# Graph layer: edge messages summed per node, GRU update, residual LayerNorm

A Trainium2 kernel in raw Bass, and a series of changes to it. Each change is traced through the code, then its result is given.

Pool gathers source rows of `x` into the `xg` ring, and the tensor engine multiplies them by one-hot matrices that the vector engine builds, so that rows are summed per destination. Low-numbered, high-degree nodes take a dense path through `psb` and `psf` into `den`; the other nodes are added group by group into `ring` on the vector engine. Each block of up to 256 nodes then passes through the stages `hh` to `ln`, which form the message, the GRU gates, the residual and the normalised rows in `yo`, and `sp` stores them. On the fast path the tensor, vector and scalar engines follow the order of `ITEMS`, and counting semaphores with cumulative values order the engines against each other. A flag computed beforehand selects a slow general path when the assumptions on the edge order do not hold.

## The inputs

The reference program's inputs, by name, type and shape:

~~~text
x: float32 [12500, 128]
src: int32 [200000]
dst: int32 [200000]
edge_type_9: int32 [200000]
L0_gnn_W_msg: float32 [128, 128]
L0_gnn_b_msg: float32 [128]
L0_gnn_edge_embed: float32 [9, 128]
L0_gnn_W_ih: float32 [384, 128]
L0_gnn_W_hh: float32 [384, 128]
L0_gnn_b_ih: float32 [384]
L0_gnn_b_hh: float32 [384]
~~~

## The kernel

This version passes the check below. Parts that the changes do not touch are left out, as marked.

~~~python
import math
import concourse.bass as bass
from concourse import mybir
from contextlib import ExitStack
N, H, E, NT = 12500, 128, 200000, 9
P = 128
G = 4
TILES = 1564
ND = 3328
BN = 256
FB = 128
RUN = 16
NQ = ND // FB
CB0 = ND // BN
MOST = 4
HI = 98
HC = NT + HI
TAIL = N - (HI - 1) * P
SPREAD = math.sqrt(E * math.sqrt(ND / N) * (1 - math.sqrt(ND / N)))
T0 = int((E * math.sqrt(ND / N) - 4.5 * SPREAD) // (G * P)) * G
TC = int((E * math.sqrt(ND / N) + 4.5 * SPREAD) // P) + 2
NG = TILES - T0
GROUPS = NG // G
EP = TILES * P
W = 96
NB = 3
RING = 17
OB = 4
KB = 3 * OB
ROUNDS = TILES // RING
GP = 256
R = 4 * BN
NBLK = (N + BN - 1) // BN
ACC = N + 100
DUMP = N
TW = (G - 1) * NT + P + 1
EPS = 1e-5
MARGIN = 100.0
PARTS = 49
XU = 4
UNITS = -(-HI // XU)
PRE = UNITS + 2
LEAD = 4
REST = 4
AHEAD = 3
SWITCH = 22
FIRST = 4
STEPS = (3, 4)
SHIFT = 3
TURN_AT = (15, 18)
XS = 3 * HI * H // 2
BW = HC * FB // 2
F32 = mybir.dt.float32
BF16 = mybir.dt.bfloat16
F16 = mybir.dt.float16
I32 = mybir.dt.int32
U16 = mybir.dt.uint16
ALU = mybir.AluOpType
ACT = mybir.ActivationFunctionType
AX = mybir.AxisListType.X
ET = mybir.EngineType
def place(rank):
    return N * (rank / E) ** 2
def width(g):
    r = min(E, T0 * P + 512 * (g + 1))
    nodes = 512 * 2.0 * N * r / (E * E)
    return min(W, 4 * math.ceil((nodes + 7.0 * math.sqrt(512.0) * nodes / 512 + 4) / 4))
def tiles_for(n, m):
    mean = E * (math.sqrt((n + m) / N) - math.sqrt(n / N))
    return math.ceil((mean + 5.5 * math.sqrt(mean) + 1) / P)
def windows_of(run):
    out, n = [], run * RUN
    while n < (run + 1) * RUN:
        m = max([1] + [k for k in range(2, MOST + 1) if n % RUN + k <= RUN and tiles_for(n, k) == 1])
        out.append((n, m, tiles_for(n, m)))
        n += m
    return out
def even_blocks():
    work = {r: sum(t for _, _, t in windows_of(r)) for r in range(ND // RUN)}
    blocks = [[] for _ in range(NQ)]
    for r in sorted(work, key=lambda r: -work[r]):
        room = [b for b in blocks if len(b) < FB // RUN]
        min(room, key=lambda b: sum(work[k] for k in b)).append(r)
    blocks.sort(key=lambda b: sum(work[k] for k in b))
    return [r for b in blocks[:1] + blocks[:0:-1] for r in b]
RUNS = even_blocks()
NODES = [r * RUN + k for r in RUNS for k in range(RUN)]
PLACE = {n: i for i, n in enumerate(NODES)}
DS = [(n, m, k, tiles) for r in RUNS for n, m, tiles in windows_of(r) for k in range(tiles)]
SLOTS_N = len(DS)
J = -(-SLOTS_N // P)
PIECES = [(0, 4), (4, 8), (8, J)]
TURNS = [(a, min(a + 4, J)) for a in range(0, J, 4)]
BANKS = ND // MOST
def pieces(e):
    n, m, _, _ = DS[e]
    out, d = [], 0
    while d < m:
        b, held = divmod(PLACE[n] + d, MOST)
        w = min(m - d, MOST - held)
        out.append((b, held, d, w))
        d += w
    return out
BANK_LAST = {b: e for e in range(SLOTS_N) for b, _, _, _ in pieces(e)}
def slot_table():
    thr = [float(n) for n, _, _, _ in DS] + [0.0] * (J * P - SLOTS_N)
    off = [float(P * k) for _, _, k, _ in DS] + [0.0] * (J * P - SLOTS_N)
    end = [float(n + m) if k == t - 1 else -1.0 for n, m, k, t in DS] + [-1.0] * (J * P - SLOTS_N)
    keys = [n * HC for n in thr]
    return [[t[j * P + p] for t in (thr, off, end, keys) for j in range(J)] for p in range(P)]
STAGES = ("hh", "ms", "ih", "rz", "t2", "th", "yt", "turn", "bn", "sd", "ln")
SLOTS = (("hh", "ms"), ("ih", "rz"), ("t2", "th", "zero"), ("yt",), (), (), (), ("turn",), ("bn",), ("sd", "ln"))
# ... lines 113 to 132 left out
    def pick(g, top):
        if first and added >= 2 * (first[0] + 1):
            return first.pop(0)
        if main and (g >= GROUPS or top - MARGIN >= BN * (main[0] + 1)):
            return main.pop(0)
        return None
# ... lines 139 to 191 left out
ITEMS, LB, UB, LATE = schedule()
WG = [width(g) for g in range(GROUPS)]
ORDER = [it[2] for it in ITEMS if it[0] == "hh"]
POS = {b: i for i, b in enumerate(ORDER)}
STORES = [BN // RUN if b < CB0 else 1 for b in ORDER]
def stored(i):
    return 16 * sum(STORES[:i + 1])
def updates_before():
    n, start, out = 0, 0, {}
    for it in ITEMS:
        if it[0] in ("G", "end"):
            start = n
        if it[0] == "hh":
            out[("sums", it[1])] = start
        out[it] = n
        if it[0] == "wrap":
            start = n + 2
        n += {"GA": 1, "zero": 1, "wrap": 2}.get(it[0], 0)
    return out
BEFORE = updates_before()
def wing(i, slow):
    return 0 if slow or i < LATE else (i - LATE + 1) % 2
def before(i, slow):
    j = i - 1
    while j >= 0 and wing(j, slow) != wing(i, slow):
        j -= 1
    return j + 1
def loaded(i, slow):
    return sum(wing(j, slow) == wing(i, slow) for j in range(i + 1))
def gnn_kernel(nc, x, xT, srcT, dstT, typT, dstG, dstC, dstS, dstB, rec, srcA, typA, dstE, low, table,
               wmT, bmsg, emb, wihT, whhT, bih, bhh, out):
    ctx = ExitStack()
    with ctx:
        def sb(name, shape, dt=F32):
            return ctx.enter_context(nc.sbuf_tensor(name, shape, dt))
        def pb(name, shape):
            return ctx.enter_context(nc.psum_tensor(name, shape, F32))
        def sem(name):
            return ctx.enter_context(nc.semaphore(name))
# ... lines 231 to 241 left out
        def early(n):
            at[0] += n
            assert at[0] <= BW
            return bw[0][:, at[0] - n:at[0]]
# ... lines 246 to 273 left out
        tohb = sb("tohb", [P, AHEAD, TW], BF16)
        ohk = sb("ohk", [P, KB, MOST * HC], BF16)
        junk = ohk[:, :, :].rearrange("p k n -> p (k n)")
        chk = junk[0:1, 0:6 * GROUPS].bitcast(F32)
        ohl = sb("ohl", [P, KB, P], BF16)
        head = ohl[:, :, :].rearrange("p k n -> p (k n)").bitcast(F32)
        tab = head[:, 0:4 * J]
        thr, off, end, keys = (tab[:, k * J:(k + 1) * J] for k in range(4))
        cnt1, cnt2, blkI, recP = (head[:, k * J:(k + 1) * J] for k in range(4, 8))
        blkI, recP = blkI.bitcast(I32), recP.bitcast(I32)
        badc = head[:, 8 * J:9 * J + 1]
        bmb = head[0:NT, 2 * H:3 * H]
        sel = sb("sel", [P, NT - 1 + P], BF16)
        tohs = sb("tohs", [P, NT])
        spare = sb("spare", [P, 1])
        mm = sb("mm", [P, 2, 2])
        wm = sb("wm", [P, H])
        em = sb("em", [NT, H])
        wih = sb("wih", [P, 3 * H])
        whh = sb("whh", [P, 3 * H])
        bi = sb("bi", [P, 3])
        bh = sb("bh", [P, 3])
        bs = sb("bs", [P, 2])
        eps = sb("eps", [P, 1])
        xb = sb("xb", [P, BN])
        xbs = [xb[:, :], mem[:, 5 * BN:6 * BN]]
        arena = sb("arena", [P, 8 * BN])
        x1 = arena[:, :].rearrange("p (c n) -> p c n", c=4)
        temps = [arena[:, 0:5 * BN], mem[:, 0:5 * BN]]
        rzs = [a[:, 0:2 * BN].rearrange("p (a n) -> p a n", a=2) for a in temps]
        tns = [a[:, 2 * BN:4 * BN].rearrange("p (a n) -> p a n", a=2) for a in temps]
        yTs = [a[:, 4 * BN:5 * BN] for a in temps]
        yo = arena[:, 5 * BN:6 * BN].rearrange("p (s h) -> p s h", s=2)
        den = arena[:, 6 * BN:8 * BN].rearrange("p (a n) -> p a n", a=2)
        st = sb("st", [P, 2, 6])
        mv = sb("mv", [P, 2, 2])
        rs = sb("rs", [P, 2])
        sd = sb("sd", [P, 2])
        x_d = nc.dram_tensor("x_split", (N, 3 * H), BF16, kind="Internal").ap()
        g_d = nc.dram_tensor("g_scratch", (2 * GP,), F32, kind="Internal").ap()
        psb = pb("psb", [P, NB, 512])
        psf = pb("psf", [P, 2, 512])
        psg = pb("psg", [P, 512])
        pA = pb("pA", [P, 512])
        pB = pb("pB", [P, 512])
        xbank = [pA[:, :], pB[:, :], psf[:, 0, :], psf[:, 1, :]]
        banks = [(pA[:, :], pB[:, :]), (psb[:, 0, :], psb[:, 1, :])]
        g2 = psg[:, 0:2 * W].rearrange("p (a w) -> p a w", a=2)
        g2s = psg[:, 0:2 * P].rearrange("p (a w) -> p a w", a=2)
        names = ("s_idx s_gl s_dt s_tl s_lb s_w s_io s_id s_d s_mg s_sg s_bg s_fl s_tab s_dc s_so "
                 "s_blk s_ptr s_z s_bad s_sum s_prm s_tm s_te s_cp s_si s_st "
                 "s_used s_oh s_grp s_acc s_ok s_kd s_eb s_fd s_toh s_tr s_sl s_main "
                 "s_pm s_ms s_hh s_pg s_rz s_t2 s_n s_y s_pt s_mv s_sd s_ln s_xc s_p1 s_xe s_p2 s_xl s_xw s_nid s_o").split()
        S = {n: sem(n) for n in names}
        s_g = [sem(f"s_g{i}") for i in range(RING)]
# ... lines 329 to 332 left out
        def xg32(slot):
            return xg[:, slot, 0:2 * H].bitcast(F32)
        def onehots(g):
            w = WG[g]
            f = ohs[:, g % AHEAD, 0:G * w]
            halves = f.bitcast(BF16).rearrange("p (g w k) -> p g w k", g=G, k=2)
            return f.rearrange("p (g w) -> p g w", g=G), halves[:, :, :, 1]
        def unit(u):
            return u * XU, min((u + 1) * XU, HI)
        def size(b):
            n = min(BN, N - b * BN)
            return b * BN, n, n // 2
        def read_flag(engine):
            return nc.values_load(flag[0:1, 0:1], engines=[engine], min_val=0, max_val=100,
                                  skip_runtime_bounds_check_because="a count of violated conditions")
        def store(sp, i):
            n0, n, q = size(ORDER[i])
            sp.wait_ge(S["s_ln"], i + 1)
            if ORDER[i] < CB0:
                for k in range(BN // RUN):
                    n, p = NODES[n0 + k * RUN], k * RUN // 2
                    sp.dma_start(out[n:n + RUN, :].rearrange("(p s) h -> p (s h)", s=2),
                                 yo[p:p + RUN // 2, :, :].rearrange("p s h -> p (s h)")).then_inc(S["s_o"], 16)
            else:
                sp.dma_start(out[n0:n0 + n, :].rearrange("(p s) h -> p (s h)", s=2),
                             yo[0:q, :, :].rearrange("p s h -> p (s h)")).then_inc(S["s_o"], 16)
        block = ctx.enter_context(nc.Block())
        @block.sync
        def _(sp):
            sp.dma_start(coarseI, dstC.partition_broadcast(P)).then_inc(S["s_dc"], 16)
            def load_x(u):
                if u >= 4:
                    sp.wait_ge(S["s_p1"], u - 3)
                h0, h1 = unit(u)
                full = min(h1, HI - 1)
                sp.dma_start(x1[:, u % 4, 0:(full - h0) * H].rearrange("p (h f) -> p h f", f=H),
                             x[h0 * P:full * P, :].rearrange("(h p) f -> p h f", p=P)).then_inc(s_xd[u % 4], 16)
                if full < h1:
                    sp.dma_start(x1[0:TAIL, u % 4, (full - h0) * H:(h1 - h0) * H],
                                 x[full * P:N, :]).then_inc(s_xd[u % 4], 16)
            load_x(0)
            load_x(1)
            sp.dma_start(gI[:, :, :], dstG).then_inc(S["s_gl"], 16)
            load_x(2)
            load_x(3)
            sp.dma_start(typI, typT).then_inc(S["s_tl"], 16)
            sp.dma_start(sortI, dstS).then_inc(S["s_so"], 16)
            sp.dma_start(dstI, dstT).then_inc(S["s_dt"], 16)
            sp.dma_start(lbF, low).then_inc(S["s_lb"], 16)
            for u in range(4, UNITS):
                load_x(u)
            sp.wait_ge(S["s_fl"], 1)
            bad = read_flag(ET.SP)
            def split_out(u):
                h0, h1 = unit(u)
                full = min(h1, HI - 1)
                sp.wait_ge(S["s_xl"], u + 1)
                sp.dma_start(x_d[h0 * P:full * P, :].rearrange("(h p) f -> p h f", p=P),
                             xs[:, h0:full, :, :].rearrange("p h c f -> p h (c f)")).then_inc(S["s_xw"], 16)
                if full < h1:
                    sp.dma_start(x_d[full * P:N, :],
                                 xs[0:TAIL, full, :, :].rearrange("p c f -> p (c f)")).then_inc(S["s_xw"], 16)
            def finish(slow):
                for i, b in enumerate(ORDER):
                    n0, n, q = size(b)
                    w = wing(i, slow)
                    if before(i, slow):
                        sp.wait_ge(S["s_y"], before(i, slow))
                    elif w:
                        sp.wait_ge(S["s_fd"], NQ)
                    sp.dma_start(xbs[w][:, 0:n], xT[:, n0:n0 + n]).then_inc(s_x[w], 16)
                    if i:
                        store(sp, i - 1)
                store(sp, NBLK - 1)
                sp.wait_ge(S["s_o"], stored(NBLK - 1))
            with sp.If(bad == 0):
                for u in range(UNITS):
                    split_out(u)
                finish(False)
            with sp.Else():
                finish(True)
        @block.gpsimd
        def _(pool):
            pool.iota(iota[:, :], [[1, MOST * HC]], base=0, channel_multiplier=0,
                      allow_small_or_imprecise_dtypes=True).then_inc(S["s_io"], 1)
            pool.memset(ident[:, :], 0.0).then_inc(S["s_id"], 1)
            pool.wait_ge(S["s_id"], 1)
            pool.affine_select(out=ident[:, :], in_=ident[:, :], compare_op=ALU.not_equal, fill=1.0,
                               base=0, pattern=[[-1, P]], channel_multiplier=1).then_inc(S["s_id"], 1)
            pool.memset(ring[:, :, :], 0.0).then_inc(S["s_z"], 1)
            pool.memset(tohb[:, :, :], 0.0).then_inc(S["s_z"], 1)
            pool.memset(sel[:, :], 0.0).then_inc(S["s_z"], 1)
            pool.wait_ge(S["s_z"], 3)
            pool.memset(sel[:, NT - 1:NT], 1.0).then_inc(S["s_z"], 1)
            pool.wait_ge(S["s_idx"], 16)
            def gather(p, split, idx=idx):
                if p >= RING:
                    pool.wait_ge(S["s_used"], p - RING + 1)
                pool.indirect_dma_start(
                    out=xg[:, p % RING, :] if split else xg32(p % RING), out_offset=None, in_=x_d if split else x,
                    in_offset=bass.IndirectOffsetOnAxis(ap=idx[:, p:p + 1], axis=0),
                ).then_inc(s_g[p % RING], 16)
            for p in range(FIRST):
                gather(p, False)
            for k, (j0, j1) in enumerate(PIECES):
                pool.wait_ge(S["s_blk"], k + 1)
                for j in range(j0, j1):
                    pool.indirect_dma_start(out=fineI[:, j, :], out_offset=None, in_=dstB,
                                            in_offset=bass.IndirectOffsetOnAxis(ap=blkI[:, j:j + 1], axis=0)
                                            ).then_inc(s_fine[k], 16)
            for k, (j0, j1) in enumerate(PIECES):
                pool.wait_ge(S["s_ptr"], k + 1)
                for j in range(j0, j1):
                    pool.indirect_dma_start(out=recI[:, j, :, :].rearrange("p e c -> p (e c)"), out_offset=None,
                                            in_=rec, in_offset=bass.IndirectOffsetOnAxis(ap=recP[:, j:j + 1], axis=1)
                                            ).then_inc(s_rec[k], 16)
            for p in range(FIRST, SWITCH * G):
                gather(p, False)
            pool.wait_ge(S["s_fl"], 1)
            bad = read_flag(ET.Pool)
            with pool.If(bad == 0):
                pool.wait_ge(S["s_xw"], 16 * (UNITS + 1))
                for p in range(SWITCH * G, NG):
                    gather(p, True)
            with pool.Else():
                pool.wait_ge(S["s_si"], 16)
                for p in range(SWITCH * G, TILES):
                    gather(p, False, slow_idx)
        @block.vector
        def _(v):
            cnt = [0]
            def link(ins):
                cnt[0] += 1
                ins.then_inc(S["s_d"], 1)
                v.wait_ge(S["s_d"], cnt[0])
            def more(ins):
                cnt[0] += 1
                ins.then_inc(S["s_d"], 1)
            def settle():
                v.wait_ge(S["s_d"], cnt[0])
# ... lines 473 to 488 left out
            def pointers(k):
                j0, j1 = PIECES[k]
                v.wait_ge(s_fine[k], 16 * (j1 - j0))
                for j in range(j0, j1):
                    more(v.tensor_scalar(junk[:, 0:P], fineI[:, j, :], thr[:, j:j + 1], None, ALU.is_lt, ALU.add,
                                         accum_out=cnt2[:, j:j + 1]))
                    settle()
                c1, c2 = cnt1[:, j0:j1], cnt2[:, j0:j1]
                link(v.scalar_tensor_tensor(out=c2, in0=c1, scalar=float(P), in1=c2, op0=ALU.mult, op1=ALU.add))
                link(v.tensor_tensor(c2, c2, off[:, j0:j1], ALU.add))
                v.tensor_scalar(recP[:, j0:j1], c2, 3.0, None, ALU.mult).then_inc(S["s_ptr"], 1)
            def dense_keys(k):
                j0, j1 = PIECES[k]
                srcs, dsts, typs = (recI[:, j0:j1, :, c] for c in range(3))
                high = hiI[:, j0:j1, :]
                low7, key0, kind0, base = (pre[:, c, j0:j1, :] for c in range(4))
                more(v.tensor_scalar(high, srcs, 7, None, ALU.arith_shift_right))
                more(v.scalar_tensor_tensor(out=base, in0=dsts, scalar=float(HC),
                                            in1=keys[:, j0:j1].unsqueeze(2).to_broadcast([P, j1 - j0, P]),
                                            op0=ALU.mult, op1=ALU.subtract))
                more(v.tensor_scalar(kind0, typs, 0.0, float(NT - 1), ALU.max, ALU.min))
                settle()
                more(v.scalar_tensor_tensor(out=low7, in0=high, scalar=float(-P), in1=srcs, op0=ALU.mult, op1=ALU.add))
                more(v.tensor_scalar(base, base, float(HC * (MOST + 1)), float(NT), ALU.min, ALU.add))
                settle()
                more(v.tensor_tensor(key0, base, high, ALU.add))
                v.tensor_tensor(kind0, kind0, base, ALU.add).then_inc(S["s_prm"], 1)
            pointers(0)
            v.wait_ge(S["s_gl"], 16)
            v.tensor_reduce(mm[:, 0, :], gI, AX, ALU.min)
            v.tensor_reduce(mm[:, 1, :], gI, AX, ALU.max).then_inc(S["s_mg"], 1)
            pointers(1)
            v.wait_ge(S["s_tl"], 16)
# ... lines 522 to 531 left out
            v.wait_ge(S["s_bg"], 16)
            link(v.tensor_scalar(gm[:, 0, 0:GROUPS], gm[:, 0, 0:GROUPS], float(ND), None, ALU.max))
            link(v.tensor_tensor(rel[:, :, :], dstI.rearrange("p (g t) -> p g t", t=G),
                                 gm[:, 0, 0:GROUPS].unsqueeze(2).to_broadcast([P, GROUPS, G]), ALU.subtract))
# ... lines 536 to 539 left out
            def part(t, k, n):
                return t[:, k * GROUPS:k * GROUPS + n]
# ... lines 542 to 549 left out
            over = chk[:, 0:GROUPS]
            fold = 1 << ((N - ND) // R).bit_length() - 1
            while fold:
                link(v.tensor_scalar(over, g0, float(ND + fold * R), float(fold * R), ALU.is_ge, ALU.mult))
                link(v.tensor_tensor(g0, g0, over, ALU.subtract))
                fold //= 2
            more(v.tensor_scalar(gbI[:, :], g0, float(ND), None, ALU.subtract))
            v.wait_ge(S["s_w"], 16 * 7)
            more(v.tensor_tensor(em[:, :], em[:, :], bmb, ALU.add))
            link(v.tensor_tensor(bs[:, :], bi[:, 0:2], bh[:, 0:2], ALU.add))
            link(v.tensor_scalar(bs[:, 1:2], bs[:, 1:2], -1.0, None, ALU.mult))
            v.wait_ge(s_rec[2], 16 * (PIECES[2][1] - PIECES[2][0]))
            v.tensor_tensor(badc[:, 0:J], recI[:, :, P - 1, 1], end, ALU.is_lt).then_inc(S["s_bad"], 1)
            v.wait_ge(S["s_sum"], 1)
            link(v.tensor_reduce(vi[:, 3:4], psg[0:1, 2 * P:2 * P + J + 1], AX, ALU.add))
            link(v.tensor_reduce(vi[:, 4:5], vi[:, 0:4], AX, ALU.add))
            v.tensor_scalar(flag[:, :], vi[:, 4:5], 100.0, None, ALU.min).then_inc(S["s_fl"], 1)
            dense_keys(2)
            v.wait_ge(S["s_io"], 1)
            v.wait_ge(S["s_z"], 4)
            v.wait_ge(S["s_fl"], 1)
            bad = read_flag(ET.DVE)
            def final(kind, i, b, slow, seen):
                n0, n, q = size(b)
                k = wing(i, slow)
                pA, pB = banks[k]
                r = rzs[k][:, :, 0:n]
                yT = yTs[k]
                o = (n0 - ND) % R
                t = tns[k][:, :, 0:n]
                xx = xbs[k][:, 0:n]
                if kind == "t2":
                    v.wait_ge(S["s_rz"], 2 * i + 2)
                    v.wait_ge(S["s_pg"], i + 1)
                    link(v.scalar_tensor_tensor(out=t[:, 0, :], in0=pB[:, 0:n], scalar=bh[:, 2:3],
                                                in1=r[:, 0, :], op0=ALU.add, op1=ALU.mult))
                    v.tensor_tensor(t[:, 1, :], t[:, 0, :], pB[:, BN:BN + n], ALU.add).then_inc(S["s_t2"], 1)
                elif kind == "yt":
                    v.wait_ge(S["s_n"], i + 1)
                    link(v.tensor_tensor(t[:, 0, :], xx, t[:, 1, :], ALU.subtract))
                    link(v.tensor_tensor(t[:, 0, :], t[:, 0, :], r[:, 1, :], ALU.mult))
                    v.wait_ge(S["s_pg"], i + 1)
                    v.scalar_tensor_tensor(out=yT[:, 0:n], in0=xx, scalar=2.0, in1=t[:, 0, :],
                                           op0=ALU.mult, op1=ALU.subtract).then_inc(S["s_y"], 1)
                elif kind == "bn":
                    v.wait_ge(S["s_pt"], i + 1)
                    for s in range(2):
                        more(v.bn_stats(st[0:q, s, :], pA[0:q, s * H:(s + 1) * H]))
                    for s in range(2):
                        v.wait_ge(S["s_d"], cnt[0] - 1 + s)
                        ins = v.bn_aggr(mv[0:q, s, :], st[0:q, s, :])
                    ins.then_inc(S["s_mv"], 1)
                elif kind == "ln":
                    v.wait_ge(S["s_sd"], i + 1)
                    if i:
                        v.wait_ge(S["s_o"], stored(i - 1))
                    link(v.reciprocal(rs[0:q, :], sd[0:q, :]))
                    for s in range(2):
                        ins = v.tensor_scalar(yo[0:q, s, :], pA[0:q, s * H:(s + 1) * H],
                                              mv[0:q, s, 0:1], rs[0:q, s:s + 1], ALU.subtract, ALU.mult)
                    ins.then_inc(S["s_ln"], 1)
                    v.wait_ge(S["s_ln"], i + 1)
                elif kind == "zero":
                    v.wait_ge(S["s_pm"], i + 1)
                    v.wait_ge(S["s_acc"], seen)
                    v.memset(ring[:, :, o:o + n], 0.0).then_inc(S["s_acc"], 1)
            linked = cnt[0]
            with v.If(bad == 0):
                settle()
                regs = {}
                def prepare(it):
# ... lines 621 to 631 left out
                    elif it[0] == "B":
# ... lines 633 to 636 left out
                        if a >= KB:
                            v.wait_ge(S["s_kd"], a - KB + len(group))
                        k, m = len(group), max(DS[e][1] for e in group)
                        def pairs(oh, value, w):
                            w = -(-w // 2)
                            return v.tensor_tensor(
                                oh[:, a % KB:a % KB + k, 0:2 * w].rearrange("p k (c t) -> p k c t", t=2),
                                iota[:, 0:2 * w].rearrange("p (c t) -> p c t", t=2).unsqueeze(1)
                                .to_broadcast([P, k, w, 2]),
                                value[:, a:a + k, :].unsqueeze(2).to_broadcast([P, k, w, 2]), ALU.is_equal)
# ... lines 647 to 654 left out
                def load_bases(table, at, k, hi):
                    _, vals = nc.values_load_multi_w_load_instructions(
                        table[0:1, at:at + k], engines=[ET.DVE], min_val=0, max_val=hi,
                        skip_runtime_bounds_check_because="the least destination of a group is a node")
                    return vals
                def consume(it):
                    seen = BEFORE[it]
                    if it[0] == "GA":
# ... lines 663 to 667 left out
                        if seen:
                            v.wait_ge(S["s_acc"], seen)
                        d = ring[:, :, bass.ds(regs[g], WG[g])]
                        v.tensor_tensor(d, d, g2[:, :, 0:WG[g]], ALU.add).then_inc(S["s_acc"], 1)
                    elif it[0] == "wrap":
                        v.wait_ge(S["s_acc"], seen)
                        m = ring[:, :, 0:W]
                        v.tensor_tensor(m, m, ring[:, :, R:R + W], ALU.add).then_inc(S["s_acc"], 1)
                        v.wait_ge(S["s_acc"], seen + 1)
                        v.memset(ring[:, :, R:R + W], 0.0).then_inc(S["s_acc"], 1)
                    elif it[0] in STAGES or it[0] == "zero":
                        final(*it, False, seen)
# ... lines 680 to 692 left out
            with v.Else():
# ... lines 694 to 701 left out
                with v.Fori(0, ROUNDS) as i:
                    for s in range(RING):
# ... lines 704 to 716 left out
                        v.drain().then_inc(S["s_sl"], 1)
                v.drain().then_inc(S["s_main"], 1)
                for i, b in enumerate(ORDER):
                    for s in STAGES:
                        final(s, i, b, True, 0)
        @block.tensor
        def _(pe):
            def split(t):
                if t < UNITS:
                    h0, h1 = unit(t)
                    m = (h1 - h0) * H
                    pe.wait_ge(s_xd[t % 4], 16 * (t // 4 + 1) + (16 if h1 == HI else 0))
                    if t >= 4:
                        pe.wait_ge(S["s_xl"], t - 3)
# ... lines 731 to 733 left out
                    pe.matmul(xbank[t % 4][:, 0:m], nid[:, :], xs[:, h0:h1, 0, :], start=False,
                              stop=True, skip_group_check=True).then_inc(S["s_p1"], 1)
                if 1 <= t <= UNITS:
                    h0, h1 = unit(t - 1)
                    m = (h1 - h0) * H
                    pe.wait_ge(S["s_xe"], t)
                    pe.matmul(xbank[(t - 1) % 4][:, 0:m], nid[:, :], xs[:, h0:h1, 1, :], start=False,
                              stop=True, skip_group_check=True).then_inc(S["s_p2"], 1)
            pe.wait_ge(S["s_id"], 2)
            pe.wait_ge(S["s_nid"], 1)
            def turn(a):
                j0, j1 = TURNS[a]
                pe.wait_ge(S["s_prm"], min(a, len(PIECES) - 1) + 1)
                for c in range(3):
                    i = 3 * a + c
                    if i >= NB:
                        pe.wait_ge(S["s_te"], i - NB + 1)
                    for j in range(j0, j1):
                        ins = pe.matmul(psb[:, i % NB, (j - j0) * P:(j - j0 + 1) * P], pre[:, c, j, :], pid[:, :],
                                        start=True, stop=True, skip_group_check=True)
                    ins.then_inc(S["s_tm"], 1)
            for t in range(PRE):
                split(t)
                if t in TURN_AT:
                    turn(TURN_AT.index(t))
            pe.wait_ge(S["s_bad"], 1)
            pe.matmul(psg[0:1, 2 * P:2 * P + J + 1], one[:, :], badc, start=True, stop=True,
                      skip_group_check=True).then_inc(S["s_sum"], 1)
            for a in range(len(TURN_AT), len(TURNS)):
                turn(a)
            pe.wait_ge(S["s_fl"], 1)
            bad = read_flag(ET.PE)
            def final(kind, i, b, slow, seen):
                n0, n, q = size(b)
                w = wing(i, slow)
                xx = xbs[w][:, 0:n]
                p = before(i, slow)
                pA, pB = banks[w]
                yT = yTs[w]
                if kind == "hh":
                    if slow:
                        pe.wait_ge(S["s_main"], 1)
                    elif b < CB0:
                        pe.wait_ge(S["s_cp"], 2 * b + 2)
                    else:
                        pe.wait_ge(S["s_acc"], seen)
                    o = (n0 - ND) % R
                    sums = den[:, :, 0:n] if b < CB0 else ring[:, :, o:o + n]
                    if slow:
                        sums = whole[:, :, n0:n0 + n]
                    if p:
                        pe.wait_ge(S["s_t2"], p)
                    if i == 0 and not slow:
                        pe.wait_ge(S["s_xl"], UNITS)
                    if w and p == 0:
                        pe.wait_ge(S["s_eb"], BANKS)
                    pe.wait_ge(s_x[w], 16 * loaded(i, slow))
                    pe.matmul(pB[:, 0:n], whh[:, 2 * H:3 * H], xx, start=True, stop=True, skip_group_check=True)
                    parts = [(0, n, sums)]
                    if slow and b < CB0:
                        parts = [(k, RUN, whole[:, :, NODES[n0 + k]:NODES[n0 + k] + RUN]) for k in range(0, n, RUN)]
                    for k, m, sums in parts:
                        pe.matmul(pB[:, BN + k:BN + k + m], wm[:, :], sums[:, 0, :], start=False, stop=False,
                                  skip_group_check=True)
                        ins = pe.matmul(pB[:, BN + k:BN + k + m], em[:, :], sums[0:NT, 1, :], start=False, stop=True,
                                        skip_group_check=True)
                    ins.then_inc(S["s_pm"], 1)
                    if p:
                        pe.wait_ge(S["s_ln"], p)
                    for k in range(2):
                        pe.matmul(pA[:, k * BN:k * BN + n], whh[:, k * H:(k + 1) * H], xx, start=(k == 0),
                                  stop=False, skip_group_check=True)
                elif kind == "ih":
                    pe.wait_ge(S["s_ms"], i + 1)
                    for k, (bank, o) in enumerate(((pA, 0), (pA, BN), (pB, BN))):
                        ins = pe.matmul(bank[:, o:o + n], wih[:, k * H:(k + 1) * H], yT[:, 0:n], start=(k == 2),
                                        stop=True, skip_group_check=True)
                    ins.then_inc(S["s_pg"], 1)
                elif kind == "turn":
                    pe.wait_ge(S["s_y"], i + 1)
                    yv = yT[:, 0:n].rearrange("f (p s) -> f s p", s=2)
                    for s in range(2):
                        ins = pe.transpose(pA[0:q, s * H:(s + 1) * H], yv[:, s, :], ident[:, :])
                    ins.then_inc(S["s_pt"], 1)
            with pe.If(bad == 0):
                pe.wait_ge(S["s_id"], 2)
                for it in ITEMS:
                    if it[0] == "G":
                        g = it[1]
                        w = WG[g]
                        oh, oh16 = onehots(g)
                        pe.wait_ge(S["s_oh"], g + 1)
                        if g:
                            pe.wait_ge(S["s_acc"], BEFORE[("GA", g - 1)] + 1)
                        for j in range(G):
                            p = g * G + j
                            pe.wait_ge(s_g[p % RING], 16 * (p // RING + 1))
                            if g < SWITCH:
                                ins = pe.matmul(g2[:, 0, 0:w], xg32(p % RING), oh[:, j, :], start=(j == 0),
                                                stop=(j == G - 1), skip_group_check=True)
                            else:
                                for c in range(3):
                                    ins = pe.matmul(g2[:, 0, 0:w], xg[:, p % RING, c * H:(c + 1) * H], oh16[:, j, :],
                                                    start=(j == 0 and c == 0), stop=(j == G - 1 and c == 2),
                                                    skip_group_check=True)
                            ins.then_inc(S["s_used"], 1)
                        for j in range(G):
                            ins = pe.matmul(g2[:, 1, 0:w], tohb[:, g % AHEAD, j * NT:j * NT + P], oh16[:, j, :], start=False,
                                            stop=(j == G - 1), skip_group_check=True)
                        ins.then_inc(S["s_grp"], 1)
                    elif it[0] == "B":
                        e = it[1]
                        _, _, k, tiles = DS[e]
                        if e == 0:
                            pe.wait_ge(S["s_te"], 3 * len(TURNS))
                        if e % OB == 0:
                            pe.wait_ge(S["s_ok"], e // OB + 1)
                        for bank, held, d, m in pieces(e):
                            if bank >= NB and held == 0 and k == 0:
                                pe.wait_ge(S["s_eb"], bank - NB + 1)
                            ins = pe.matmul(psb[:, bank % NB, held * HC:(held + m) * HC], ohl[:, e % KB, :],
                                            ohk[:, e % KB, d * HC:(d + m) * HC], start=(k == 0), stop=(k == tiles - 1),
                                            skip_group_check=True)
                        ins.then_inc(S["s_kd"], 1)
                    elif it[0] == "F":
                        _, q, f = it
                        if f == 0:
# ... lines 861 to 863 left out
                            elif q >= 2:
                                pe.wait_ge(S["s_cp"], q - 1)
                        for h in range(HI * f // PARTS, HI * (f + 1) // PARTS):
                            kk = P if h < HI - 1 else TAIL
# ... lines 868 to 893 left out
        def _(act):
            act.dma_start(idx[:, :], srcT).then_inc(S["s_idx"], 16)
            act.dma_start(tab, table).then_inc(S["s_tab"], 16)
            act.dma_start(wm[:, :], wmT).then_inc(S["s_w"], 16)
            act.dma_start(em[:, :], emb).then_inc(S["s_w"], 16)
            act.dma_start(bmb, bmsg.partition_broadcast(NT)).then_inc(S["s_w"], 16)
            act.dma_start(wih[:, :], wihT).then_inc(S["s_w"], 16)
            act.dma_start(whh[:, :], whhT).then_inc(S["s_w"], 16)
            act.dma_start(bi[:, :], bih).then_inc(S["s_w"], 16)
            act.dma_start(bh[:, :], bhh).then_inc(S["s_w"], 16)
            def split(t):
                if t < UNITS:
                    h0, h1 = unit(t)
                    act.wait_ge(s_xd[t % 4], 16 * (t // 4 + 1) + (16 if h1 == HI else 0))
                    act.copy(xs[:, h0:h1, 0, :], x1[:, t % 4, 0:(h1 - h0) * H].rearrange("p (h f) -> p h f", f=H)
                             ).then_inc(S["s_xc"], 1)
                for back, c, done, ready in ((1, 1, "s_xe", "s_p1"), (2, 2, "s_xl", "s_p2")):
                    if back <= t < UNITS + back:
                        h0, h1 = unit(t - back)
                        act.wait_ge(S[ready], t - back + 1)
                        act.copy(xs[:, h0:h1, c, :], xbank[(t - back) % 4][:, 0:(h1 - h0) * H]
                                 .rearrange("p (h f) -> p h f", f=H)).then_inc(S[done], 1)
            def turned(a):
                j0, j1 = TURNS[a]
                cols, n = slice(j0 * P, j1 * P), (j1 - j0) * P
                for c in range(3):
                    i = 3 * a + c
                    act.wait_ge(S["s_tm"], i + 1)
                    if c < 2:
                        act.copy(prm[:, c, cols, :], psb[:, i % NB, 0:n].unsqueeze(2).to_broadcast([P, n, 2])
                                 ).then_inc(S["s_te"], 1)
                    else:
                        act.copy(dtyp[:, cols], psb[:, i % NB, 0:n]).then_inc(S["s_te"], 1)
# ... lines 927 to 939 left out
            bad = read_flag(ET.Activation)
            def final(kind, i, b, slow):
                n0, n, q = size(b)
                w = wing(i, slow)
# ... lines 944 to 946 left out
                if kind == "ms":
# ... lines 948 to 950 left out
                    if w and p == 0:
                        act.wait_ge(S["s_fd"], NQ)
                    act.copy(msg[:, 0:n], pB[:, BN:BN + n]).then_inc(S["s_ms"], 1)
                elif kind == "rz":
                    act.wait_ge(S["s_pg"], i + 1)
                    if p:
                        act.wait_ge(S["s_y"], p)
                    for k in range(2):
                        act.activation(rz[:, k, 0:n], pA[:, k * BN:k * BN + n], ACT.Sigmoid,
                                       bias=bs[:, k:k + 1], scale=1.0 if k == 0 else -1.0).then_inc(S["s_rz"], 1)
                elif kind == "th":
                    act.wait_ge(S["s_t2"], i + 1)
                    act.activation(tn[:, 1, 0:n], tn[:, 1, 0:n], ACT.Tanh, bias=bi[:, 2:3]).then_inc(S["s_n"], 1)
                elif kind == "sd":
                    act.wait_ge(S["s_mv"], i + 1)
                    if i:
                        act.wait_ge(S["s_ln"], i)
                    act.activation(sd[0:q, :], mv[0:q, :, 1], ACT.Sqrt, bias=eps[0:q, 0:1]).then_inc(S["s_sd"], 1)
            with act.If(bad == 0):
                for it in ITEMS:
# ... lines 971 to 982 left out
                    elif it[0] == "C":
# ... lines 984 to 988 left out
                        act.copy(den[0:NT, 1, o:o + FB], psf[0:NT, q % 2, FB:2 * FB])
                        act.copy(den[:, 0, o:o + FB], psf[:, q % 2, 0:FB]).then_inc(S["s_cp"], 1)
                    elif it[0] in STAGES:
                        final(*it, False)
# ... lines 993 to 998 left out
def kernel(x, src, dst, edge_type_9, L0_gnn_W_msg, L0_gnn_b_msg, L0_gnn_edge_embed, L0_gnn_W_ih,
# ... lines 1000 to 1004 left out
    def lay(a):
        return np.ascontiguousarray(a)
    def turned(a, fill):
        a = np.asarray(a)
        return np.concatenate([a[cut:], np.full(EP - E, fill, a.dtype), a[:cut]])
    def by_tile(a, fill):
        return lay(turned(a, fill).reshape(TILES, P).T)
    def repeated(a, n):
        return np.concatenate([a, np.repeat(a[-1:], n - a.shape[0])])
# ... lines 1014 to 1017 left out
    def rows(a, fill, part):
        return lay(turned(a, fill)[part].reshape(-1, P).T)
# ... lines 1020 to 1044 left out
    args = [nc.dram_tensor(f"in_{k}", a.shape, mybir.dt.from_np(a.dtype), kind="ExternalInput").ap()
            for k, a in arrays.items()]
    out = nc.dram_tensor("out_0", (N, H), F32, kind="ExternalOutput").ap()
# ... lines 1048 to 1051 left out
~~~

## The check

Each version is built for the chip and then run in the instruction-level simulator with its race detector on. The run must end, and the outputs must be finite and agree with the reference within bounds. A version can fail by a data race (a PSUM bank conflict among them), a semaphore race, a deadlock, NaN or inf, wrong values, a read of memory that it has not written, or a refusal by the build. The simulator fills memory that was never written with NaN and refuses most reads of bytes that still belong to an earlier tile.

## Change 1, to the kernel above

This one passes the check and is taken as given; some later changes start from it.

~~~diff
--- before.py
+++ after.py
@@ -26,7 +26,7 @@
 NB = 3
 RING = 17
 OB = 4
-KB = 3 * OB
+KB = 2 * OB
 ROUNDS = TILES // RING
 GP = 256
 R = 4 * BN
@@ -295,6 +295,8 @@
         bh = sb("bh", [P, 3])
         bs = sb("bs", [P, 2])
         eps = sb("eps", [P, 1])
+        tr1 = sb("tr1", [P, 128], mybir.dt.float32r)
+        tr2 = sb("tr2", [P, 256], mybir.dt.float32r)
         xb = sb("xb", [P, BN])
         xbs = [xb[:, :], mem[:, 5 * BN:6 * BN]]
         arena = sb("arena", [P, 8 * BN])
@@ -432,6 +434,8 @@
                     out=xg[:, p % RING, :] if split else xg32(p % RING), out_offset=None, in_=x_d if split else x,
                     in_offset=bass.IndirectOffsetOnAxis(ap=idx[:, p:p + 1], axis=0),
                 ).then_inc(s_g[p % RING], 16)
+            pool.memset(tr1[:, :].bitcast(F32), 0.0)
+            pool.memset(tr2[:, :].bitcast(F32), 0.0).then_inc(S["s_io"], 1)
             for p in range(FIRST):
                 gather(p, False)
             for k, (j0, j1) in enumerate(PIECES):
@@ -565,7 +569,7 @@
             link(v.tensor_reduce(vi[:, 4:5], vi[:, 0:4], AX, ALU.add))
             v.tensor_scalar(flag[:, :], vi[:, 4:5], 100.0, None, ALU.min).then_inc(S["s_fl"], 1)
             dense_keys(2)
-            v.wait_ge(S["s_io"], 1)
+            v.wait_ge(S["s_io"], 2)
             v.wait_ge(S["s_z"], 4)
             v.wait_ge(S["s_fl"], 1)
             bad = read_flag(ET.DVE)
@@ -817,6 +821,8 @@
                     ins.then_inc(S["s_pt"], 1)
             with pe.If(bad == 0):
                 pe.wait_ge(S["s_id"], 2)
+                pe.wait_ge(S["s_io"], 2)
+                pe.matmul(pA[:, 0:256], tr1[:, :], tr2[:, 0:256], start=True, stop=True, skip_group_check=True)
                 for it in ITEMS:
                     if it[0] == "G":
                         g = it[1]
~~~

## Change 2, to the kernel above

~~~diff
--- before.py
+++ after.py
@@ -401,9 +401,14 @@
                     elif w:
                         sp.wait_ge(S["s_fd"], NQ)
                     sp.dma_start(xbs[w][:, 0:n], xT[:, n0:n0 + n]).then_inc(s_x[w], 16)
-                    if i:
+                    if i >= LATE + 2:
+                        store(sp, i - 2)
+                    elif 0 < i < LATE:
                         store(sp, i - 1)
-                store(sp, NBLK - 1)
+                    elif i == LATE + 1:
+                        store(sp, LATE - 1)
+                for i in range(max(LATE, NBLK - 2), NBLK):
+                    store(sp, i)
                 sp.wait_ge(S["s_o"], stored(NBLK - 1))
             with sp.If(bad == 0):
                 for u in range(UNITS):
~~~

The change makes `finish` issue the stores of later blocks one load further behind, with a separate case around `LATE` and a closing loop for the remaining blocks. Two things are to be checked: whether every block is stored exactly once and in the order that `stored(i)` counts, and whether each `ln` wait on `s_o` can be met by a store that `sp` reaches without needing that `ln`.

`NBLK` is 49. The branch `0 < i < LATE` stores blocks 0 to `LATE - 2`, `i == LATE` stores none, `i == LATE + 1` stores `LATE - 1`, and `i >= LATE + 2` stores `LATE` to 46. The closing loop stores 47 and 48. For a `LATE` from 1 to 47 each block is stored once in rising order, as `stored(i)` sums them.

`store(sp, k)` waits for `s_ln` at k + 1. On the fast path the load now ahead of it has `before` equal to k + 1, at k = `LATE - 1` and beyond, so it waits for `s_y` at k + 1. `ln` needs `sd`, `sd` needs `bn`, `bn` needs `turn`, and `turn` waits for that same `s_y`, so the store gains no new dependency. With `finish(True)` the load waits for `s_y` at k + 2, and the vector engine runs `yt` of block k + 1 ahead of the `ln` that needs store k.

The earlier load is safe too: the `yt` that its `s_y` counts follows `s_pg`, which comes behind `hh`'s reads of `xx`.

Verdict: it passes the check.

Result: the version passed the check.

## Change 3, to the kernel above

~~~diff
--- before.py
+++ after.py
@@ -771,12 +771,6 @@
                 pA, pB = banks[w]
                 yT = yTs[w]
                 if kind == "hh":
-                    if slow:
-                        pe.wait_ge(S["s_main"], 1)
-                    elif b < CB0:
-                        pe.wait_ge(S["s_cp"], 2 * b + 2)
-                    else:
-                        pe.wait_ge(S["s_acc"], seen)
                     o = (n0 - ND) % R
                     sums = den[:, :, 0:n] if b < CB0 else ring[:, :, o:o + n]
                     if slow:
~~~

The change removes the waits on `s_main`, `s_cp` and `s_acc` at the head of the `hh` stage in the tensor engine's `final`. Two things are to be checked: whether `act`'s copies into `den` are complete before the `wm` and `em` matmuls read them, and whether the vector engine's additions into `ring` are complete before the same matmuls read that buffer.

Item `C` on `act` fills `den` with two copies of `FB` = 128 columns, and the second, into `den[:, 0, o:o + FB]`, adds 1 to `s_cp`. A block has 256 columns, so block b is complete at `s_cp` 2b + 2, the count of the removed wait. For the first block `hh` still waits for `s_xl` at 25 and for `s_x`, which count the split copies and the load of `xT`. The `s_cp` wait in `F` asks for q - 1: 1 at q = 2, and 24 at the last q, 25, while block 12 needs 26. The `wm` matmul therefore reads 256 columns of `den`, inside `arena`, while `act` can still be writing the second 128.

`GA` adds into `ring` on the vector engine and raises `s_acc`. A `G` item waits for the preceding group's addition, but group 191 is the last and has no `G` behind it, so blocks that read its sums lose their direct wait. This is a second risk. `pick` offers block 0 once two `C` items are added, long before group 191, so the unordered read of `den` is met first.

Verdict: it fails with a data race.

Result: the version failed with a data race.

~~~text
RaceCondition: Single-core race (core 0)
READ(arena) without proper synchronization with prior op WRITE(arena) which is Activation instruction #212, but this READ is only synchronized with Activation instructions through #210.
Prior Instruction I-36169 : ACT TensorCopy out=[dt.float32@arena_set+1664:[[2048, 128], [1, 128]]] in=[dt.float32@psf_set+512:[[1024, 128], [1, 128]]]  update:S[s_cp]++1
Current Instruction I-20421 :  PE Matmult out=[dt.float32@pB_set+256:[[512, 128], [1, 256]]] in=[dt.float32@arena_set+1536:[[2048, 128], [1, 256]], dt.float32@wm_set:[[128, 128], [1, 128]]] start_tensor_calc=False stop_tensor_calc=False tile_size=(128, 128) tile_position=(0, 0) 
~~~

## Change 4, on top of change 2

~~~diff
--- before.py
+++ after.py
@@ -776,12 +776,6 @@
                 pA, pB = banks[w]
                 yT = yTs[w]
                 if kind == "hh":
-                    if slow:
-                        pe.wait_ge(S["s_main"], 1)
-                    elif b < CB0:
-                        pe.wait_ge(S["s_cp"], 2 * b + 2)
-                    else:
-                        pe.wait_ge(S["s_acc"], seen)
                     o = (n0 - ND) % R
                     sums = den[:, :, 0:n] if b < CB0 else ring[:, :, o:o + n]
                     if slow:
@@ -803,11 +797,6 @@
                         ins = pe.matmul(pB[:, BN + k:BN + k + m], em[:, :], sums[0:NT, 1, :], start=False, stop=True,
                                         skip_group_check=True)
                     ins.then_inc(S["s_pm"], 1)
-                    if p:
-                        pe.wait_ge(S["s_ln"], p)
-                    for k in range(2):
-                        pe.matmul(pA[:, k * BN:k * BN + n], whh[:, k * H:(k + 1) * H], xx, start=(k == 0),
-                                  stop=False, skip_group_check=True)
                 elif kind == "ih":
                     pe.wait_ge(S["s_ms"], i + 1)
                     for k, (bank, o) in enumerate(((pA, 0), (pA, BN), (pB, BN))):
~~~

The change removes from the `hh` stage the waits on `s_main`, `s_cp` and `s_acc`, the wait on `s_ln`, and the two `whh` matmuls into `pA`. Two things are to be checked: whether the sums in `den`, `ring` or `whole` are complete when the `wm` and `em` matmuls read them, and whether `pA` holds this block's `whh` products when the `wih` matmuls accumulate there.

For b below `CB0` = 13, `sums` is `den[:, :, 0:n]`, a part of `arena` that `act` fills 128 columns at a time, raising `s_cp` by 1 per half. In the version it starts from, `hh` asks for 2b + 2, both halves. Now block 0 reaches its `wm` matmul behind waits on `s_t2` and `s_x`, which count the vector engine's `t2` of the preceding blocks and the `xT` load. An `F` item shows `s_cp` only at q - 1, which is one half at q = 2 and at most 24, while block 12 needs 26. The matmul reads all 256 columns of `sums[:, 0, :]`, and nothing in `hh` orders `act`'s copy of the second half before it: a data race on `arena`. The `ring` and `whole` reads lose their waits in the same lines.

In `pA`, the `ih` matmuls for k = 0 and 1 have `start` false and add where written bits are set. The `whh` products are gone, so they meet older contents, the preceding block's `turn` among them, and the `s_ln` wait that let that block's `ln` finish is gone too. These are further faults. On `pe`, a block's `hh` precedes its `ih`, so within a block `den` is met first.

Verdict: it fails with a data race.

Result: the version failed with a data race.

~~~text
RaceCondition: Single-core race (core 0)
READ(arena) without proper synchronization with prior op WRITE(arena) which is Activation instruction #212, but this READ is only synchronized with Activation instructions through #210.
Prior Instruction I-35878 : ACT TensorCopy out=[dt.float32@arena_set+1664:[[2048, 128], [1, 128]]] in=[dt.float32@psf_set+512:[[1024, 128], [1, 128]]]  update:S[s_cp]++1
Current Instruction I-20413 :  PE Matmult out=[dt.float32@pB_set+256:[[512, 128], [1, 256]]] in=[dt.float32@arena_set+1536:[[2048, 128], [1, 256]], dt.float32@wm_set:[[128, 128], [1, 128]]] start_tensor_calc=False stop_tensor_calc=False tile_size=(128, 128) tile_position=(0, 0) 
~~~

## Change 5, on top of change 1

~~~diff
--- before.py
+++ after.py
@@ -821,7 +821,7 @@
                     ins.then_inc(S["s_pt"], 1)
             with pe.If(bad == 0):
                 pe.wait_ge(S["s_id"], 2)
-                pe.wait_ge(S["s_io"], 2)
+                pe.wait_ge(S["s_w"], 16 * 7)
                 pe.matmul(pA[:, 0:256], tr1[:, :], tr2[:, 0:256], start=True, stop=True, skip_group_check=True)
                 for it in ITEMS:
                     if it[0] == "G":
~~~

The change replaces the tensor engine's wait for `s_io` at 2, ahead of the matmul of `tr1` and `tr2`, with a wait for `s_w` at `16 * 7`. Two things are to be checked: whether both `pool` memsets are ordered before that matmul reads `tr1` and `tr2`, and whether `s_w` reaches `16 * 7` without depending on work behind this wait.

`tr1` and `tr2` are written by two Pool memsets, and the second adds 1 to `s_io`, taking it from 1 to 2. The version it starts from lets `pe` wait for that 2. The new line waits for `s_w`, which seven `act` DMAs raise by 16 each to 112; Pool adds nothing to it. `s_id` at 2 covers Pool only through `affine_select`, and `s_fl` is raised by the vector engine before its own `s_io` wait.

Pool's later `rec` gathers do reach `s_fl`, but "GPSIMD Engine Reference" of the Trainium skill says that a Pool instruction's completion gates what waits on its semaphore and does not hold back the next instruction. The gathers therefore do not stand for the memsets. The matmul reads `tr2`, and `tr1`, unordered with their writes. `hh` later overwrites `pA[:, 0:256]` with `start=(k == 0)`, so a chip's outputs would not carry the value; the unordered read is the fault.

The seven DMAs sit at the head of `act`'s block without waits, and the vector engine needs the same 112 before `s_fl`, so the wait itself passes.

Verdict: it fails with a data race.

Result: the version failed with a data race.

~~~text
RaceCondition: Single-core race (core 0)
READ(tr2) without proper synchronization with prior op WRITE(tr2) which is Pool instruction #14, but this READ is only synchronized with Pool instructions through #11.
Prior Instruction I-961 :  PL Memset out=[dt.float32@tr2_set:[[256, 128], [1, 256]]] mode=Const constant=0  update:S[s_io]++1
Current Instruction I-18730 :  PE Matmult wait:S[s_w]>=112 out=[dt.float32@pA_set:[[512, 128], [1, 256]]] in=[dt.float32r@tr2_set:[[256, 128], [1, 256]], dt.float32r@tr1_set:[[128, 128], [1, 128]]] start_tensor_calc=True stop_tensor_calc=True tile_size=(128, 128) tile_position=(0, 0) 
~~~

## Change 6, on top of change 1

~~~diff
--- before.py
+++ after.py
@@ -569,7 +569,7 @@
             link(v.tensor_reduce(vi[:, 4:5], vi[:, 0:4], AX, ALU.add))
             v.tensor_scalar(flag[:, :], vi[:, 4:5], 100.0, None, ALU.min).then_inc(S["s_fl"], 1)
             dense_keys(2)
-            v.wait_ge(S["s_io"], 2)
+            v.wait_ge(S["s_io"], 1)
             v.wait_ge(S["s_z"], 4)
             v.wait_ge(S["s_fl"], 1)
             bad = read_flag(ET.DVE)
~~~

The change lowers the vector engine's wait on `s_io` from 2 to 1, while the `pool` memset of `tr2` still increments it and the tensor engine still waits for 2. Two things are to be checked: whether `s_io` at 1 guarantees that `iota` is complete for the vector engine, and whether no vector instruction relies on the memsets that the second increment marks.

`pool.iota` is the first instruction of the gpsimd block and adds the first 1 to `s_io`. The memset of `tr2` adds the second. Between them Pool waits for `s_z` at 3, which the memsets of `ring`, `tohb` and `sel` raise. Each Q7 core takes Pool instructions in order, and an instruction completes when all eight cores are done, so `s_z` at 3 means that `iota` has completed too. The memset of `tr2` starts after that, and its increment cannot be the one that brings `s_io` to 1. The vector engine's `pairs` thus reads a complete `iota`.

`tr1` and `tr2` are operands of the one matmul on `pe`, and that engine keeps `pe.wait_ge(S["s_io"], 2)` in front of it. The `tr1` memset has no increment of its own, but every core runs it ahead of `tr2`'s, so 2 covers both. The vector engine's use of `ring` and `tohb` is covered by the next line, `v.wait_ge(S["s_z"], 4)`, whose four increments are `ring`, `tohb` and the two writes of `sel`. No vector read depended on the second count.

Verdict: it passes the check.

Result: the version passed the check.
